# A change to a kernel

A Trainium2 kernel in raw Bass. Each change is traced through the code before it is run; then its result is given, and at the end why.

## The inputs

From the reference program:

~~~python
kernel_name = 'mk_flamingo_gated_d2_seqx_r8_72f58e'
~~~

The reference program's inputs, by name, type and shape:

~~~text
x: float32 [8, 128, 512]
ctx_4096: float32 [8, 128, 512]
mask_SxS2_bk0: bool [128, 128]
g_xattn: float32 [2]
g_ffn: float32 [2]
L0_ffn_lora_A: float32 [8, 16, 512]
L0_ffn_lora_B: float32 [8, 512, 16]
L0_ffn_W: float32 [512, 512]
L0_ffn_bias: float32 [512]
L0_ffn_lora_weights: float32 [8]
L1_xattn_w_q: float32 [512, 512]
L1_xattn_w_k: float32 [128, 512]
L1_xattn_w_v: float32 [128, 512]
L1_xattn_w_out: float32 [512, 512]
L1_ffn_A: float32 [64, 16, 512]
L1_ffn_B: float32 [64, 512, 16]
L1_ffn_Wr: float32 [64, 512]
~~~

## The kernel

This version passes the check below. Parts that the changes do not touch are left out, as marked.

~~~python
from contextlib import ExitStack
import numpy as np
import concourse.bass as bass
from concourse import mybir
F32 = mybir.dt.float32
BF16 = mybir.dt.bfloat16
F32R = mybir.dt.float32r
ALU = mybir.AluOpType
ACT = mybir.ActivationFunctionType
AX = mybir.AxisListType.X
B, S, D = 8, 128, 512
P = 128
C = D // P
PAIRS = B // 2
EPS = 1e-5
DELAYS = 9
TAKEN = -2.0 ** 127
HALF = S // 2
STAND_IN = -1.5 * 2.0 ** 127
FILL = 7
HEADS, GROUPS, DH = 32, 8, 16
HPG = HEADS // GROUPS
PAIRS_G = GROUPS // 2
VW = DH + 1
SLOTS = (0, 1, 0), (0, 0, 1)
TOP_ROW = 3 * 32
STACK = TOP_ROW + 4
EXPERTS, TOPK, RANK = 64, 16, 16
KR = EXPERTS * RANK
KC = KR // P
def transform_matrices():
    t = np.arange(S)
    r = np.arange(S)
    re = r <= HALF
    k = np.where(re, r, r - HALF)
    a = 2 * np.pi * np.outer(k, t) / S
    cos, sin = np.cos(a), np.sin(a)
    sin[HALF] = 0.0
    fa = np.where(re[:, None], cos, -sin)
    w = np.where((k == 0) | (k == HALF), 1.0, 2.0)[:, None] / S
    g1 = np.where(re[:, None], w * cos, -w * sin)
    g2 = np.where(re[:, None], w * sin, w * cos)
    h1 = 0.5 * np.where(re[:, None], w * cos, w * sin)
    h2 = 0.5 * np.where(re[:, None], -w * sin, w * cos)
    h2[0, :] = 0.5
    hr = r < HALF
    kk = np.where(hr, r, r - HALF) + 0.5
    o = 2 * np.pi * np.outer(kk, t) / S
    oc, os = np.cos(o), np.sin(o)
    less_last = np.eye(S)
    less_last[:, S - 1] -= 1.0
    fo = np.where(hr[:, None], oc, -os)
    j1 = (1.0 / S) * np.where(hr[:, None], oc, os)
    j2 = (1.0 / S) * np.where(hr[:, None], -os, oc)
    return {"FA": fa.T, "FL": (fo @ less_last).T, "FO": fo.T,
            "G1": g1, "G2": g2, "H1": h1, "H2": h2, "J1": j1, "J2": j2, "ID": np.eye(S)}
MATS = list(transform_matrices())
def flamingo_kernel(nc, x, ctx_in, mask, mask_t, gates, w_base, lora_a, lora_b, lora_w, bias, wq, wk, wv, wo,
                    moe_a, moe_b, w_router, mats, parity, out):
    with ExitStack() as st:
        def sb(name, shape, dt=F32):
            return st.enter_context(nc.sbuf_tensor(name, shape, dt))
        def sem(name):
            return st.enter_context(nc.semaphore(name))
        def sems(name):
            return [sem(f"{name}{u}") for u in (0, 1)]
        X = sb("X", [P, B, D])
# ... lines 68 to 76 left out
        WQ = sb("WQ", [P, 2, C, D], F32R)
        WK = sb("WK", [P, 2, C, P], F32R)
        WV = sb("WV", [P, 2, C, P], F32R)
        WO = sb("WO", [P, 2, C, D], F32R)
# ... lines 81 to 90 left out
        def sb1(name, shape, dt=F32):
            return early.enter_context(nc.sbuf_tensor(name, shape, dt))
        M = sb1("M", [P, len(MATS), S])
        mat = {n: M[:, k, :] for k, n in enumerate(MATS)}
        W0 = sb1("W0", [P, C, D])
        W0p = sb1("W0p", [P, 2, C, D], F32R)
        xT2 = sb1("xT2", [P, 2, 2, C, P], F32R)
        xn2 = sb1("xn2", [P, 2, D])
        LA = sb1("LA", [P, D])
        LB = sb1("LB", [P, D])
        lw = sb1("lw", [P, 2])
        BI = sb1("BI", [P, D])
        spectra = sb1("spectra", [P, 2, 4, D])
        x_spec = sb1("x_spec", [P, 2, D])
        raw_attn = [sb1(f"raw_attn{n}", [P, C, w])[:] for n, w in enumerate((D, P, P))]
        raw_attn += [raw.rearrange("p (c n) -> p c n", c=C)]
        products = sb1("products", [P, 2, 4, D])
# ... lines 108 to 122 left out
        MA = sb("MA", [P, 2, C, KR], F32R)
        MB = sb("MB", [P, 2, KC, D], F32R)
        WR = sb("WR", [P, 2, C, EXPERTS], F32R)
        cT = sb("cT", [P, C, 2, 2, P], F32R)
        qp = sb("qp", [P, 2, 2, HPG, S], F32R)
        kp = sb("kp", [P, 2, 2, 2, S], F32R)
        kf = sb("kf", [P, 2, 2, S])
        qst = sb("qst", [P, 2, PAIRS_G, D], F32R)
        kst = sb("kst", [P, 2, PAIRS_G, 2, S], F32R)
        vx = sb("vx", [P, 2, GROUPS, VW])
        xT3 = xT.rearrange("p u w c n -> p (u w c n)").rearrange("p (c w u n) -> p c w u n", c=C, w=2, u=2)
        att, aT = xn, xT
        ET = sb("ET", [P, 4, HPG, S])
        mx = sb("mx", [P, 2, 2, PAIRS_G, HPG])
        mT = sb("mT", [HEADS, 2, 2, S], F32R)
        iden = sb("iden", [P, 2, 4 * HPG])
        hg = [ET[:, 2 * u:2 * u + 2, :, :].rearrange("p a h (k r) -> p (a h k) r", r=RANK) for u in (0, 1)]
        hT = [qst[:, u, :, :].rearrange("p a (c n) -> p a c n", n=P).rearrange("p (w a) c n -> p w (a c) n", w=2) for u in (0, 1)]
        rl = ctx_s[:, :, 0:2 * EXPERTS].rearrange("p u (k e) -> p u k e", k=2)
        re, rk, G = (ctx_s[:, :, k * EXPERTS:(k + 1) * EXPERTS] for k in (2, 3, 4))
        rt = ctx_s[:, :, 5 * EXPERTS:5 * EXPERTS + 16].rearrange("p u (k e) -> p u k e", k=2)
        rs = ctx_s[:, :, 5 * EXPERTS + 16:5 * EXPERTS + 20]
        q_turn = nc.dram_tensor("q_turn", (P, 2, 2, HPG * S), F32, kind="Internal").ap()
        k_turn = nc.dram_tensor("k_turn", (P, 2, 2, 2 * S), F32, kind="Internal").ap()
        bank = st.enter_context(nc.psum_tensor("bank", [P, 8, D], F32))
        x_in, ctx_ld = [sem(f"x_in{b}") for b in range(B)], sems("ctx_ld")
        rest_in = sem("rest_in")
        mats_in, gate_in, mask_in = sem("mats_in"), sem("gate_in"), sem("mask_in")
        lora_in = sem("lora_in")
        attn_in, attn_high, x_spec_out = sem("attn_in"), sem("attn_high"), sem("x_spec_out")
        raw_in, raw_scaled, raw_high, raw_split = (sem(n) for n in ("raw_in", "raw_scaled", "raw_high", "raw_split"))
        consts_set, tanh_done, scaled = sem("consts_set"), sem("tanh_done"), sem("scaled")
        ready_bf = sem("ready_bf")
        bn_done = [sem(f"bn_done{p}") for p in range(4)]
        mv_done = [sem(f"mv_done{p}") for p in range(4)]
        stats_done = [sem(f"stats_done{p}") for p in range(4)]
        rstd_done = [sem(f"rstd_done{p}") for p in range(4)]
        normed = [sem(f"normed{p}") for p in range(4)]
        x_new = [sems(f"x_new{p}_") for p in range(4)]
        a_mm, cyc_mm, cT_mm = sem("a_mm"), sem("cyc_mm"), sems("cT_mm")
        half_mm, cyc_twice, half_twice = sems("half_mm"), sems("cyc_twice"), sems("half_twice")
        cyc_out, half_out = sem("cyc_out"), sem("half_out")
        corr_prod, corr_mm = sem("corr_prod"), sem("corr_mm")
        top8, neg_top, less8, next8, ninth_set = (sem(n) for n in ("top8", "neg_top", "less8", "next8", "ninth_set"))
        less9, kept_mask, vals_sub, vals_exp = (sem(n) for n in ("less9", "kept_mask", "vals_sub", "vals_exp"))
        exp_c, vals_sum, inv_sum, w_built = (sem(n) for n in ("exp_c", "vals_sum", "inv_sum", "w_built"))
        wt_mm, wt_out, we_mm, wo_mm, spec_prod, inv_mm = (sem(n) for n in ("wt_mm", "wt_out", "we_mm", "wo_mm", "spec_prod", "inv_mm"))
        lora_mm, lora_folded, w0_high, w0_low = (sem(n) for n in ("lora_mm", "lora_folded", "w0_high", "w0_low"))
        x_bias = sem("x_bias")
        xT_mm = [sem(f"xT_mm{p}") for p in range(4)]
        xT_high = [sem(f"xT_high{p}") for p in range(4)]
        xT_low = [sem(f"xT_low{p}") for p in range(4)]
        y_mm = sem("y_mm")
        cT_high, cT_low, q_mm, q_high, q_low, k_mm, v_mm, k_set, k_high, k_low, v_set = (
            sem(n) for n in ("cT_high", "cT_low", "q_mm", "q_high", "q_low", "k_mm", "v_mm", "k_set", "k_high", "k_low", "v_set"))
        ones_set = sem("ones_set")
        stacked, maxima_in = sems("stacked"), sems("maxima_in")
        q_away, k_away = sem("q_away"), sem("k_away")
        score_mm, row_max, mT_mm, mT_high, mT_low = (sem(n) for n in ("score_mm", "row_max", "mT_mm", "mT_high", "mT_low"))
        less_mm, probs, av_mm = (sem(n) for n in ("less_mm", "probs", "av_mm"))
        inv_den, att_set, aT_mm, aT_high, aT_low, o_mm = (
            sem(n) for n in ("inv_den", "att_set", "aT_mm", "aT_high", "aT_low", "o_mm"))
        r_mm, h_mm, r_top, r_less, r_top2, r_less2, r_neg, r_exp, r_kept, r_sum, r_inv, gate_set = (
            sem(n) for n in ("r_mm", "h_mm", "r_top", "r_less", "r_top2", "r_less2", "r_neg", "r_exp",
                             "r_kept", "r_sum", "r_inv", "gate_set"))
        hg_set, hT_mm, hT_high, hT_low, e_mm, stored = (
            sem(n) for n in ("hg_set", "hT_mm", "hT_high", "hT_low", "e_mm", "stored"))
        attn_weights = (wq, WQ), (wk, WK), (wv, WV), (wo, WO)
        N_ATTN = len(attn_weights)
        staged = [(w_router, WR, None, 1.0)]
        staged += [(moe_a[:, c:c + 2, :], MA[:, :, c:c + 2, :], None, 1.0) for c in range(0, C, 2)]
        staged += [(moe_b[:, c:c + 4, :], MB[:, :, c:c + 4, :], 3, 2.0) for c in range(0, KC, 4)]
        FIRST = {4: (("c", 0), ("c", 1), ("x", 0), ("x", 1)), 5: (("k", 0), ("q", 0), ("q", 1)), 6: (("v", 1),), 7: ()}
        LORA_BANK = 3, 1, 2, 3
        RING, INPUT_BANK, LESS_RING, AV_BANK, SPARE = (0, 1), 2, (3, 4), (5, 6), 7
        TURNED_MAX = INPUT_BANK, SPARE
        STEPS = 2 * GROUPS
        MAX_BANKS = 8
        MAX_RING = *RING, *LESS_RING
        def max_bank(u, n):
            if u == 0 or n < MAX_FIRST:
                return bank[:, MAX_RING[n % 4], :]
            return bank[:, RING[n % 2], :]
        MAX_FIRST = 4
        MAX_STEPS = 0, 1
        MAX_TURN = 3
        AHEAD = {1: ("c", 0), 3: ("x", 0), 4: ("c", 1), 5: ("x", 1), 7: ("q", 0), 9: ("q", 1), 11: ("k", 0), 13: ("v", 1)}
        AHEAD_BANK = {("x", 0): INPUT_BANK, ("x", 1): INPUT_BANK, ("c", 0): INPUT_BANK, ("c", 1): INPUT_BANK,
                      ("q", 0): RING[0], ("q", 1): RING[1], ("k", 0): INPUT_BANK, ("v", 1): RING[1]}
        FIRST_BANK = {**AHEAD_BANK, ("c", 1): RING[1], ("x", 0): RING[0], ("x", 1): LESS_RING[0]}
        def input_bank(pair, item, n):
            first = isinstance(pair, int) and pair == 0
            return bank[:, (FIRST_BANK if first else AHEAD_BANK)[item, n], :]
        block = st.enter_context(nc.Block())
        @block.sync
        def _(sp):
            for u in (0, 1):
                for p in range(4):
                    sp.sem_inc(x_new[p][u], 1)
            sp.dma_start(M[:, 0:2, :], mats[:, 0:2, :]).then_inc(mats_in, 16)
            for u in (0, 1):
                sp.dma_start(ctx_s[:, u, :], ctx_in[u]).then_inc(ctx_ld[u], 16)
                sp.dma_start(X[:, u, :], x[u]).then_inc(x_in[u], 16)
            sp.dma_start(M[:, 2:, :], mats[:, 2:, :]).then_inc(rest_in, 16)
            def both_halves(b, u):
                sp.wait_ge(cyc_out, 2 * b + 2)
                sp.dma_start(B1s[u][HALF + 1:S], B1s[u][1:HALF]).then_inc(cyc_twice[u], 16)
                sp.dma_start(B2s[u][1:HALF], B2s[u][HALF + 1:S]).then_inc(cyc_twice[u], 16)
                sp.dma_start(B2s[u][0:1], ctx_in[b, S - 1:S]).then_inc(cyc_twice[u], 16)
                sp.wait_ge(half_out, 2 * b + 2)
                sp.dma_start(C1s[u][HALF:S], C1s[u][0:HALF]).then_inc(half_twice[u], 16)
                sp.dma_start(C2s[u][0:HALF], C2s[u][HALF:S]).then_inc(half_twice[u], 16)
            both_halves(0, 0)
            sp.dma_start(X[:, 2, :], x[2]).then_inc(x_in[2], 16)
            both_halves(1, 1)
            for b in range(3, B):
                sp.dma_start(X[:, b, :], x[b]).then_inc(x_in[b], 16)
            for tile, src in (W0, w_base), (LA, lora_a), (LB, lora_b), (lw[:, 0:1], lora_w), (BI, bias):
                sp.dma_start(tile[:], src).then_inc(lora_in, 16)
            for tile, src in (mask_u8[:, 0, :], mask), (mask_u8[:, 1, :], mask_t), (par[:], parity):
                sp.dma_start(tile, src).then_inc(mask_in, 16)
            with sp.Fori(0, PAIRS - 1) as i:
                for u in (0, 1):
                    sp.dma_start(ctx_s[:, u, :], ctx_in[2 * i + u + 2]).then_inc(ctx_ld[u], 16)
                for u in (0, 1):
                    both_halves(2 * i + u + 2, u)
            for u in (0, 1):
                sp.dma_start(ctx_s[:, u, :], ctx_in[u]).then_inc(ctx_ld[u], 16)
            def stack(pair, after_group):
                def keys_away():
                    sp.wait_ge(k_low, pair + 1)
                    sp.dma_start(k_turn, kp[:].rearrange("p w u e n -> p w u (e n)").bitcast(F32)).then_inc(k_away, 16)
                if not after_group:
                    keys_away()
                sp.wait_ge(q_low, 2 * pair + 2)
                sp.dma_start(q_turn, qp[:].rearrange("p w u j n -> p w u (j n)").bitcast(F32)).then_inc(q_away, 16)
                if after_group:
                    keys_away()
                sp.wait_ge(q_away, 16 * pair + 16)
                for u in (0, 1):
                    if after_group:
                        after_group(u)
                    for slot, part in enumerate(SLOTS[0]):
                        sp.dma_start(qst[32 * slot:32 * slot + 32, u, :, :].bitcast(F32),
                                     q_turn.rearrange("(r p) w u n -> w u p r n", p=32)[part, u]).then_inc(stacked[u], 16)
                    if u == 0:
                        sp.wait_ge(k_away, 16 * pair + 16)
                    for slot, part in enumerate(SLOTS[1]):
                        sp.dma_start(kst[32 * slot:32 * slot + 32, u, :, :, :].rearrange("p r e n -> p r (e n)").bitcast(F32),
                                     k_turn.rearrange("(r p) w u n -> w u p r n", p=32)[part, u]).then_inc(stacked[u], 16)
            def maxima(i, u):
                sp.wait_ge(mT_low, 2 * i + u + 1)
                for e in (0, 1):
                    for part in (0, 1):
                        row = TOP_ROW + 2 * e + part
                        sp.dma_start(qst[row:row + 1, u, :, :].rearrange("p r (j n) -> p (r j) n", j=HPG).bitcast(F32),
                                     mT[16 * e:16 * e + 16, u, part, :].bitcast(F32)).then_inc(maxima_in[u], 16)
            stack(0, None)
            maxima(0, 0)
            with sp.Fori(0, PAIRS - 1) as i:
                for u in (0, 1):
                    sp.wait_ge(cT_mm[u], i + 1)
                    sp.dma_start(ctx_s[:, u, :], ctx_in[2 * i + u + 2]).then_inc(ctx_ld[u], 16)
                maxima(i, 1)
                stack(i + 1, lambda u: sp.wait_ge(less_mm, STEPS * i + GROUPS * (u + 1)))
                maxima(i + 1, 0)
            maxima(PAIRS - 1, 1)
            with sp.Fori(0, PAIRS) as i:
                for u in (0, 1):
                    sp.wait_ge(x_new[3][u], i + 2)
                    sp.dma_start(out[2 * i + u], X[:, 2 * i + u, :]).then_inc(stored, 16)
            sp.wait_ge(stored, 16 * B)
        @block.gpsimd
        def _(pool):
            g = nc.gpsimd
            g.memset(zero_eps[:, 0:1], 0.0).then_inc(consts_set, 1)
            g.memset(zero_eps[:, 1:2], EPS).then_inc(consts_set, 1)
            g.memset(neg_half[:], -0.5).then_inc(consts_set, 1)
            g.memset(less[:], STAND_IN).then_inc(consts_set, 1)
            g.memset(ninth[:], STAND_IN).then_inc(consts_set, 1)
            pool.wait_ge(consts_set, 5)
            def inverse_std(p, b, u):
                pool.wait_ge(stats_done[p], b + 1)
                pool.wait_ge(consts_set, 5)
                g.tensor_tensor(rstd[:, bass.ds(b, 1)], stats[:, b, 1:2], neg_half[:], ALU.pow).then_inc(rstd_done[p], 1)
            def correlation_products(b, u, i):
                pool.wait_ge(x_spec_out, b + 1)
                pool.wait_ge(cyc_twice[u], 48 * i + 48)
                for n, Bs in enumerate((B1s[u], B2s[u])):
                    g.tensor_tensor(spec[u][n], x_spec[:, u, :], Bs, ALU.mult).then_inc(corr_prod, 1)
            for b in (0, 1):
# ... lines 314 to 316 left out
            for b in range(2, B):
                inverse_std(0, b, b % 2)
            for n, (src, _) in enumerate(attn_weights):
                pool.dma_start(raw_attn[n], src).then_inc(attn_in, 16)
            def split(n):
# ... lines 322 to 325 left out
                pool.dma_start(w, src).then_inc(raw_in, 16)
                scales = sum(x[2] is not None for x in staged[:n])
                pool.wait_ge(raw_in, 16 * (n + 1))
                if gate is not None:
                    g.tensor_scalar(w, w, tg[:, gate:gate + 1], factor, ALU.mult, ALU.mult).then_inc(raw_scaled, 1)
                    pool.wait_ge(raw_scaled, scales + 1)
# ... lines 332 to 334 left out
            pool.wait_ge(tanh_done, 1)
            pool.wait_ge(lora_in, 16 * 5)
            g.tensor_scalar(lw[:, 1:2], lw[:, 0:1], tg[:, 1:2], 2.0, ALU.mult, ALU.mult).then_inc(scaled, 1)
            pool.wait_ge(scaled, 1)
# ... lines 339 to 341 left out
            with pool.Fori(0, PAIRS - 1) as i:
                for u in (0, 1):
                    b = 2 * i + u
                    pool.wait_ge(inv_mm, b + 1)
                    correlation_products(b + 2, u, i + 1)
                    inverse_std(1, b, u)
            pool.wait_ge(attn_in, 16 * N_ATTN)
            g.tensor_scalar(raw_attn[3], raw_attn[3], tg[:, 2:3], 1.0, ALU.mult, ALU.mult).then_inc(scaled, 1)
            for n, (_, parts) in enumerate(attn_weights):
                pool.wait_ge(attn_high, n + 1)
                g.tensor_tensor(parts[:, 1], raw_attn[n], parts[:, 0].bitcast(F32), ALU.subtract).then_inc(raw_split, 1)
# ... lines 353 to 375 left out
        def _(act):
            a = nc.scalar
            act.dma_start(g_in[:], gates).then_inc(gate_in, 16)
            act.dma_start(ident, mats[:, MATS.index("ID"), :]).then_inc(rest_in, 16)
            act.wait_ge(gate_in, 16)
            a.activation(tg[:], g_in[:], ACT.Tanh).then_inc(tanh_done, 1)
            def copy(dst, src):
                return a.activation(dst, src, ACT.Copy)
            def spectra_out(b, u, i):
                k = 4 * u
                act.wait_ge(cyc_mm, b + 1)
                copy(B1s[u][0:HALF + 1], bank[0:HALF + 1, k + 3, :]).then_inc(cyc_out, 1)
                copy(B2s[u][HALF:S], bank[HALF:S, k + 3, :]).then_inc(cyc_out, 1)
                act.wait_ge(half_mm[u], i + 1)
                copy(C1s[u][0:HALF], bank[0:HALF, k + 1, :]).then_inc(half_out, 1)
                copy(C2s[u][HALF:S], bank[HALF:S, k + 1, :]).then_inc(half_out, 1)
                act.wait_ge(a_mm, b + 1)
                copy(x_spec[:, u, :], bank[:, k + 2, :]).then_inc(x_spec_out, 1)
            def weights(b, u):
                k = 4 * u
                act.wait_ge(neg_top, b + 1)
                act.wait_ge(less8, C * b + C)
                for c in range(C):
                    a.activation(expc[:, u, c, :], bank[:, k + 0, c * S:(c + 1) * S], ACT.Exp,
                                 bias=ntop[:, u, c:c + 1]).then_inc(exp_c, 1)
                act.wait_ge(vals_sub, b + 1)
                a.activation(vals[:, u, :, :], vals[:, u, :, :], ACT.Exp).then_inc(vals_exp, 1)
            def weights_turned(b, u):
                act.wait_ge(wt_mm, b + 1)
                copy(wT[:, u, :], bank[:, 4 * u + 2, :]).then_inc(wt_out, 1)
            for u in (0, 1):
                spectra_out(u, u, 0)
# ... lines 408 to 415 left out
            act.wait_ge(scaled, 5)
            for n, (_, parts) in enumerate(attn_weights):
                copy(parts[:, 0], raw_attn[n]).then_inc(attn_high, 1)
            weights(B - 1, 1)
# ... lines 420 to 423 left out
            def ahead_high(pair, item, n):
# ... lines 425 to 436 left out
                elif item == "k":
                    act.wait_ge(k_set, 2 * pair + 2)
                    copy(kp[:, 0, :, :, :], kf[:]).then_inc(k_high, 1)
            def turned_high(b, u):
                act.wait_ge(xT_mm[1], b + 1)
                copy(xT2[:, u, 0, :, :], bank[:, 6 + u, :]).then_inc(xT_high[1], 1)
# ... lines 443 to 451 left out
            def experts_high(b, u):
                act.wait_ge(xT_mm[3], b + 1)
                copy(xT[:, u, 0, :, :], bank[:, 4 * u, :]).then_inc(xT_high[3], 1)
            def router_exp(b, u):
                act.wait_ge(r_neg, b + 1)
                act.wait_ge(r_less, b + 1)
                a.activation(re[:, u, :], bank[:, 4 * u + 1, 0:EXPERTS], ACT.Exp, bias=rs[:, u, 0:1]).then_inc(r_exp, 1)
            def minus_maxima(i, u):
                act.wait_ge(mT_mm, 2 * i + u + 1)
                a.activation(mT[:, u, 0, :], bank[0:HEADS, TURNED_MAX[u], 0:S], ACT.Copy, scale=-1.0).then_inc(mT_high, 1)
            def attention(i, ahead):
                for s in range(STEPS):
                    if s >= 4:
                        act.wait_ge(av_mm, STEPS * i + s - 3)
                    act.wait_ge(less_mm, STEPS * i + s + 1)
                    a.activation(ET[:, s % 4, :, :], bank[:, LESS_RING[s % 2], :], ACT.Exp,
                                 scale=DH ** -0.5).then_inc(probs, 1)
                    if s == MAX_TURN:
                        minus_maxima(i, 1)
                    if ahead and s in AHEAD:
                        ahead_high(i + 1, *AHEAD[s])
                    if s == 12:
                        act.wait_ge(aT_mm, 2 * i + 1)
                        copy(aT[:, 0, 0, :, :], bank[:, SPARE, :]).then_inc(aT_high, 1)
                if not ahead:
                    experts_high(0, 0)
                act.wait_ge(aT_mm, 2 * i + 2)
# ... lines 479 to 488 left out
            def turned_gated_high(b, u):
                for q in (0, 1):
                    act.wait_ge(hT_mm, 2 * b + q + 1)
                    copy(hT[u][:, 0, 4 * q:4 * q + 4, :], bank[:, 4 * u + q, :]).then_inc(hT_high, 1)
# ... lines 493 to 502 left out
        def _(dve):
            v = nc.vector
            def settle():
                v.memset(tick[:], 0.0)
            def token_stats(p, b, u):
                settle()
                v.bn_stats(bn[:, u, :], X[:, b, :]).then_inc(bn_done[p], 1)
                dve.wait_ge(bn_done[p], b + 1)
                settle()
                v.bn_aggr(mv[:, u, :], bn[:, u, :]).then_inc(mv_done[p], 1)
                dve.wait_ge(mv_done[p], b + 1)
                v.tensor_tensor(stats[:, b, :], mv[:, u, :], zero_eps[:], ALU.add).then_inc(stats_done[p], 1)
            def low(dst, whole, high):
                return v.tensor_tensor(dst, whole, high.bitcast(F32), ALU.subtract)
            def normalise(p, b, u):
                dve.wait_ge(rstd_done[p], b + 1)
                v.tensor_scalar((xn2 if p == 1 else xn)[:, u, :], X[:, b, :], stats[:, b, 0:1], rstd[:, bass.ds(b, 1)],
                                ALU.subtract, ALU.mult).then_inc(normed[p], 1)
            dve.wait_ge(consts_set, 5)
            def first_stats(b):
                dve.wait_ge(x_in[b], 16)
                v.bn_stats(bn[:, b % 2, :], X[:, b, :]).then_inc(bn_done[0], 1)
                dve.wait_ge(bn_done[0], b + 1)
                v.bn_aggr(mv[:, b % 2, :], bn[:, b % 2, :]).then_inc(mv_done[0], 1)
                dve.wait_ge(mv_done[0], b + 1)
                v.tensor_tensor(stats[:, b, :], mv[:, b % 2, :], zero_eps[:], ALU.add).then_inc(stats_done[0], 1)
            def pick_nine(b, u):
# ... lines 530 to 534 left out
                dve.wait_ge(top8, C * b + C)
                v.tensor_scalar(ntop[:, u, :], top9[:, u, :, 0], -1.0, None, ALU.mult).then_inc(neg_top, 1)
                for c in range(C):
                    v.match_replace(less[:, u, 0, c, 0:S], top9[:, u, c, 0:8], corr[:, c, :], TAKEN).then_inc(less8, 1)
# ... lines 539 to 548 left out
            def delay_weights(b, u):
# ... lines 550 to 553 left out
                dve.wait_ge(less9, C * b + C)
                v.tensor_scalar(kept[:, u, :, :], less[:, u, 1, :, 0:S], TAKEN, None, ALU.is_equal).then_inc(kept_mask, 1)
                dve.wait_ge(vals_exp, b + 1)
                v.reduce_sum(vsum[:, u, 0, :], vals[:, u, :, :], AX).then_inc(vals_sum, 1)
# ... lines 558 to 565 left out
            def delay_products(b, u, i):
                k = 4 * u
                dve.wait_ge(we_mm, b + 1)
                v.tensor_tensor(spec[u][0], bank[:, k + 3, :], B1s[u], ALU.mult).then_inc(spec_prod, 1)
                v.tensor_tensor(spec[u][1], bank[:, k + 3, :], B2s[u], ALU.mult).then_inc(spec_prod, 1)
                dve.wait_ge(wo_mm, b + 1)
                dve.wait_ge(half_twice[u], 32 * i + 32)
                v.tensor_tensor(spec[u][2], bank[:, k + 1, :], C1s[u], ALU.mult).then_inc(spec_prod, 1)
                v.tensor_tensor(spec[u][3], bank[:, k + 1, :], C2s[u], ALU.mult).then_inc(spec_prod, 1)
            def add_delayed(b, u, i):
                dve.wait_ge(inv_mm, b + 1)
                v.scalar_tensor_tensor(X[:, b, :], bank[:, 4 * u, :], tg[:, 0:1], X[:, b, :],
                                       ALU.mult, ALU.add).then_inc(x_new[0][u], 1)
                dve.wait_ge(x_new[0][u], i + 2)
                token_stats(1, b, u)
            def correlate_step(b, u, i, last_steps=False):
                if not last_steps:
                    normalise(0, b + 2, u)
                delay_products(b, u, i)
                pick_nine(b + 1, 1 - u)
                delay_weights(b + 1, 1 - u)
                add_delayed(b, u, i)
# ... lines 588 to 600 left out
            def fold(c):
                dve.wait_ge(scaled, 3)
                dve.wait_ge(lora_mm, c + 1)
                v.tensor_tensor(W0[:, c, :], bank[:, LORA_BANK[c], :], W0[:, c, :], ALU.add).then_inc(lora_folded, 1)
# ... lines 605 to 610 left out
            add_delayed(B - 1, 1, PAIRS - 1)
            dve.wait_ge(rest_in, 32)
            v.tensor_copy(ident_bf[:], ident).then_inc(ready_bf, 1)
            dve.wait_ge(mask_in, 48)
            v.tensor_scalar(never[:], mask_u8[:], 0.0, TAKEN, ALU.is_equal, ALU.mult).then_inc(ready_bf, 1)
            def turned_low(b, u):
                dve.wait_ge(xT_high[1], b + 1)
                low(xT2[:, u, 1, :, :], bank[:, 6 + u, :], xT2[:, u, 0, :, :]).then_inc(xT_low[1], 1)
            def add_feed_forward(b, u, i):
                dve.wait_ge(x_bias, b + 1)
                dve.wait_ge(y_mm, b + 1)
                v.tensor_tensor(X[:, b, :], bank[:, 4 + u, :], x_plus_bias[u], ALU.add).then_inc(x_new[1][u], 1)
                dve.wait_ge(x_new[1][u], i + 2)
                token_stats(2, b, u)
            def ahead_low(pair, item, n):
# ... lines 626 to 632 left out
                elif item == "q":
                    dve.wait_ge(q_high, 4 * pair + 2 * n + 2)
                    js = slice(2 * n, 2 * n + 2)
                    for u in (0, 1):
                        last = low(qp[:, 1, u, js, :], o.rearrange("p (j u n) -> p j u n", j=2, u=2)[:, :, u, :],
                                   qp[:, 0, u, js, :])
                    last.then_inc(q_low, 1)
                elif item == "k":
                    dve.wait_ge(k_mm, pair + 1)
# ... lines 642 to 645 left out
                    dve.wait_ge(k_high, pair + 1)
                    low(kp[:, 1, :, :, :], kf[:], kp[:, 0, :, :, :]).then_inc(k_low, 1)
            def values(pair, u):
                dve.wait_ge(v_mm, 2 * pair + u + 1)
                v.tensor_copy(vx[:, u, :, 0:DH], bank[:, AHEAD_BANK["kv"[u], u], (2 + u) * S:(3 + u) * S]
                              .rearrange("p (g w) -> p g w", w=DH)).then_inc(v_set, 1)
            turned_low(0, 0)
            for u in (0, 1):
# ... lines 654 to 675 left out
            def experts_low(b, u):
                dve.wait_ge(xT_high[3], b + 1)
                low(xT[:, u, 1, :, :], bank[:, 4 * u, :], xT[:, u, 0, :, :]).then_inc(xT_low[3], 1)
            def choose_experts(b, u):
# ... lines 680 to 683 left out
                dve.wait_ge(r_top, b + 1)
                v.tensor_scalar(rs[:, u, 0:1], rt[:, u, 0, 0:1], -1.0, None, ALU.mult).then_inc(r_neg, 1)
                v.match_replace(rl[:, u, 0, :], rt[:, u, 0, :], s, TAKEN).then_inc(r_less, 1)
                dve.wait_ge(r_less, b + 1)
# ... lines 688 to 700 left out
                dve.wait_ge(r_inv, b + 1)
                v.tensor_scalar(G[:, u, :], rk[:, u, :], rs[:, u, 2:3], None, ALU.mult).then_inc(gate_set, 1)
                dve.wait_ge(gate_set, b + 1)
            def gated(b, u):
                for q in (0, 1):
                    dve.wait_ge(h_mm, 2 * b + q + 1)
                    v.tensor_tensor(hg[u][:, 32 * q:32 * q + 32, :],
                                    bank[:, 4 * u + 2 + q, :].rearrange("p (k r) -> p k r", r=RANK),
                                    G[:, u, 32 * q:32 * q + 32].unsqueeze(2).broadcast_to([P, 32, RANK]),
                                    ALU.mult).then_inc(hg_set, 1)
            def attended(b, u, half):
                m = bank[:, AV_BANK[half], 0:4 * HPG * VW].rearrange("p (h w) -> p h w", w=VW)
                dve.wait_ge(av_mm, GROUPS * b + 4 * half + 4)
                v.reciprocal(iden[:, half, :], m[:, :, DH]).then_inc(inv_den, 1)
                dve.wait_ge(inv_den, 2 * b + half + 1)
                o = att[:, u, half * 256:(half + 1) * 256].rearrange("p (h w) -> p h w", w=DH)
                v.tensor_tensor(o, m[:, :, 0:DH], iden[:, half, :].unsqueeze(2).broadcast_to([P, 4 * HPG, DH]),
                                ALU.mult).then_inc(att_set, 1)
            def attention_low(i, u):
                dve.wait_ge(aT_high, 2 * i + u + 1)
                low(aT[:, u, 1, :, :], bank[:, SPARE, :], aT[:, u, 0, :, :]).then_inc(aT_low, 1)
            def add_attention(i, u):
                b = 2 * i + u
                dve.wait_ge(o_mm, b + 1)
                v.tensor_tensor(X[:, b, :], bank[:, SPARE, :], X[:, b, :], ALU.add).then_inc(x_new[2][u], 1)
            def row_maxima(b, u, banks):
                for n in banks:
                    half, r = n // 4, n % 4
                    dve.wait_ge(score_mm, MAX_BANKS * b + n + 1)
                    v.reduce_max(mx[:, u, :, r, 2 * half:2 * half + 2].rearrange("p e j -> p j e"),
                                 max_bank(u, n).rearrange("p (j e s) -> p j e s", j=2, e=2), AX).then_inc(row_max, 1)
            def maxima_low(b, u):
                dve.wait_ge(mT_high, b + 1)
                v.scalar_tensor_tensor(mT[:, u, 1, :], bank[0:HEADS, TURNED_MAX[u], 0:S], -1.0, mT[:, u, 0, :].bitcast(F32),
                                       ALU.mult, ALU.subtract).then_inc(mT_low, 1)
            def attention(i, ahead):
                row_maxima(2 * i + 1, 1, range(MAX_FIRST))
                if ahead:
                    for u in (0, 1):
                        normalise(2, 2 * i + 2 + u, u)
                for s in range(STEPS):
                    if s in MAX_STEPS:
                        row_maxima(2 * i + 1, 1, range(MAX_FIRST + 2 * s, MAX_FIRST + 2 * s + 2))
                    if s == MAX_TURN:
                        maxima_low(2 * i + 1, 1)
                    if ahead and s in AHEAD:
                        ahead_low(i + 1, *AHEAD[s])
                    if not ahead and s == 2:
                        for u in (0, 1):
                            token_stats(3, u, u)
# ... lines 751 to 754 left out
                    if s == 15:
                        add_attention(i, 0)
                        if not ahead:
                            normalise(3, 0, 0)
                attended(2 * i + 1, 1, 1)
                if not ahead:
                    experts_low(0, 0)
                if ahead:
# ... lines 763 to 772 left out
                add_attention(i, 1)
                if not ahead:
                    gated(0, 0)
                    experts_low(1, 1)
# ... lines 777 to 781 left out
            def turned_gated_low(b, u):
                for q in (0, 1):
                    dve.wait_ge(hT_high, 2 * b + q + 1)
                    low(hT[u][:, 1, 4 * q:4 * q + 4, :], bank[:, 4 * u + q, :], hT[u][:, 0, 4 * q:4 * q + 4, :]).then_inc(hT_low, 1)
            def add_experts(b, u):
                dve.wait_ge(e_mm, b + 1)
                v.tensor_tensor(X[:, b, :], bank[:, 4 * u + 2, :], X[:, b, :], ALU.add).then_inc(x_new[3][u], 1)
            def experts_step(b, u, last_steps=False):
                if not last_steps:
                    token_stats(3, b + 2, u)
                turned_gated_low(b, u)
                if not last_steps:
                    normalise(3, b + 2, u)
                choose_experts(b + 1, 1 - u)
                gated(b + 1, 1 - u)
                if not last_steps:
                    experts_low(b + 2, u)
                add_experts(b, u)
# ... lines 800 to 807 left out
        def _(pe):
            t = nc.tensor
            def mm(o, l, r, start=True, stop=True):
                return t.matmul(o, l, r, start=start, stop=stop)
            def mm3(o, l, r, start=True, stop=True):
                mm(o, l[0], r[0], start, False)
                mm(o, l[0], r[1], False, False)
                return mm(o, l[1], r[0], False, stop)
            def transposes(o, src):
                for c in range(C):
                    last = t.transpose(o[:, c * P:(c + 1) * P], src[:, c * P:(c + 1) * P], ident)
                return last
            pe.wait_ge(mats_in, 16)
            def spectra(b, u, i, read=None):
                k, c_in = 4 * u, ctx_s[:, u, :]
                pe.wait_ge(ctx_ld[u], 16 * i + 16)
                if read is not None:
                    pe.wait_ge(spec_prod, read)
                mm(bank[:, k + 3, :], mat["FA"], c_in).then_inc(cyc_mm, 1)
                mm(bank[:, k + 1, :], mat["FL"], c_in).then_inc(half_mm[u], 1)
                pe.wait_ge(normed[0], b + 1)
                mm(bank[:, k + 2, :], mat["FA"], xn[:, u, :]).then_inc(a_mm, 1)
            def correlate(b, u, i):
                pe.wait_ge(x_new[0][u], i + 1)
                pe.wait_ge(corr_prod, 2 * b + 2)
                for c in range(C):
                    cs = slice(c * P, (c + 1) * P)
                    mm(bank[:, 4 * u, cs], spec[u][0][:, cs], mat["G1"], stop=False)
                    last = mm(bank[:, 4 * u, cs], spec[u][1][:, cs], mat["G2"], start=False)
                last.then_inc(corr_mm, 1)
            def weight_spectra(b, u):
                k = 4 * u
                pe.wait_ge(w_built, C * b + C)
                pe.wait_ge(x_spec_out, b + 1)
                for c in range(C):
                    last = t.transpose(bank[:, k + 2, c * P:(c + 1) * P], wts[:, u, c, :], ident)
                last.then_inc(wt_mm, 1)
                pe.wait_ge(cyc_out, 2 * b + 2)
                pe.wait_ge(half_out, 2 * b + 2)
                pe.wait_ge(wt_out, b + 1)
                mm(bank[:, k + 3, :], mat["FA"], wT[:, u, :]).then_inc(we_mm, 1)
                mm(bank[:, k + 1, :], mat["FO"], wT[:, u, :]).then_inc(wo_mm, 1)
            def delayed_sum(b, u):
                for n, name in enumerate(("H1", "H2", "J1", "J2")):
                    pe.wait_ge(spec_prod, 4 * b + n + 1)
                    last = mm(bank[:, 4 * u, :], mat[name], spec[u][n], start=n == 0, stop=n == 3)
                last.then_inc(inv_mm, 1)
            def correlate_step(b, u, i, last_steps=False):
                weight_spectra(b, u)
                correlate(b + 1, 1 - u, i + u)
                if not last_steps:
                    spectra(b + 2, u, i + 1, read=4 * b + 4)
                delayed_sum(b, u)
            for u in (0, 1):
                spectra(u, u, 0)
            pe.wait_ge(rest_in, 32)
            correlate(0, 0, 0)
            with pe.Fori(0, PAIRS - 1) as i:
                for u in (0, 1):
                    correlate_step(2 * i + u, u, i)
            correlate_step(B - 2, 0, PAIRS - 1, last_steps=True)
            pe.wait_ge(lora_in, 16 * 5)
            pe.wait_ge(scaled, 3)
            def low_rank(c):
                mm(bank[:, LORA_BANK[c], :], LA[:, c * P:(c + 1) * P], LB[:]).then_inc(lora_mm, 1)
# ... lines 873 to 878 left out
            def turned(b, u):
                pe.wait_ge(normed[1], b + 1)
                transposes(bank[:, 6 + u, :], xn2[:, u, :]).then_inc(xT_mm[1], 1)
            def feed_forward(b, u, i):
                pe.wait_ge(x_new[1][u], i + 1)
                pe.wait_ge(xT_low[1], b + 1)
                for c in range(C):
                    last = mm3(bank[:, 4 + u, :], [xT2[:, u, w, c, :] for w in (0, 1)],
                               [W0p[:, w, c, :] for w in (0, 1)], c == 0, c == C - 1)
                last.then_inc(y_mm, 1)
# ... lines 889 to 891 left out
            def ahead_mm(pair, item, n, after_maxima=None):
                o = input_bank(pair, item, n)
                if item == "x":
                    pe.wait_ge(normed[2], 2 * pair + n + 1)
                    if after_maxima is not None:
                        pe.wait_ge(cT_low, 2 * pair + n + 1)
                    transposes(o, xn[:, n, :]).then_inc(xT_mm[2], 1)
                elif item == "c":
                    pe.wait_ge(ctx_ld[n], 16 * pair + 16 * PAIRS + 16)
                    if after_maxima is not None and n == 1:
                        pe.wait_ge(xT_low[2], 2 * pair + 1)
                    elif after_maxima is not None:
                        pe.wait_ge(mT_low, after_maxima)
                    transposes(o, ctx_s[:, n, :]).then_inc(cT_mm[n], 1)
                elif item == "q":
                    pe.wait_ge(xT_low[2], 2 * pair + 2)
                    if n == 1:
                        pe.wait_ge(cT_low, 2 * pair + 2)
                    for j in (0, 1):
                        js = slice((2 * n + j) * P, (2 * n + j + 1) * P)
                        for c in range(C):
                            last = mm3(o[:, j * 2 * S:(j + 1) * 2 * S], [WQ[:, w, c, js] for w in (0, 1)],
                                       [xT3[:, c, w, :, :] for w in (0, 1)], c == 0, c == C - 1)
                    last.then_inc(q_mm, 1)
                elif item == "k":
                    pe.wait_ge(cT_low, 2 * pair + 2)
                    values_mm(o, 0)
                    for c in range(C):
                        last = mm3(o[:, 0:2 * S], [WK[:, w, c, :] for w in (0, 1)], [cT[:, c, w, :, :] for w in (0, 1)],
                                   c == 0, c == C - 1)
                    last.then_inc(k_mm, 1)
                elif item == "v":
                    pe.wait_ge(q_low, 2 * pair + 2)
                    values_mm(o, 1)
            def values_mm(o, u):
                for c in range(C):
                    last = mm3(o[:, (2 + u) * S:(3 + u) * S], [cT[:, c, w, u, :] for w in (0, 1)],
                               [WV[:, w, c, :] for w in (0, 1)], c == 0, c == C - 1)
                last.then_inc(v_mm, 1)
            with pe.Fori(0, PAIRS // 2) as i:
                for u in (0, 1):
                    turned(2 * i + u + 1, 1 - u)
                    feed_forward(2 * i + u, u, i)
            pe.wait_ge(raw_split, N_ATTN)
            for b in range(B // 2, B):
                if b + 1 < B:
                    turned(b + 1, 1 - b % 2)
                feed_forward(b, b % 2, b // 2)
                for item in FIRST[b]:
                    ahead_mm(0, *item)
            pe.wait_ge(ready_bf, 2)
            pe.wait_ge(ones_set, 6)
            attn_rows = slice(0, STACK)
            def scores_for_max(i, u, banks):
                b = 2 * i + u
                for n in banks:
                    half, r = n // 4, n % 4
                    o = max_bank(u, n)
                    if n == 0:
                        pe.wait_ge(stacked[u], 16 * 6 * i + 16 * 6)
                    if n == 1 and u == 0:
                        pe.wait_ge(v_set, b + 2)
                    if n >= 4:
                        pe.wait_ge(row_max, MAX_BANKS * b + n - (3 if u == 0 or n < 6 else 1))
                    elif u == 1:
                        pe.wait_ge(row_max, MAX_BANKS * b)
                    mm(o, ident_bf[:], never[:, 0, :].unsqueeze(1).broadcast_to([P, 4, S]), stop=False)
                    for jl in (0, 1):
                        j = 2 * half + jl
                        last = mm(o[:, jl * 256:(jl + 1) * 256], qst[0:TOP_ROW, u, r, j * P:(j + 1) * P],
                                  kst[0:TOP_ROW, u, r, :, :], False, jl == 1)
                    last.then_inc(score_mm, 1)
            def turned_maxima(i, u):
                b = 2 * i + u
                if u == 1:
                    pe.wait_ge(x_new[2][1], i + 1)
                pe.wait_ge(row_max, MAX_BANKS * b + MAX_BANKS)
                t.transpose(bank[0:HEADS, TURNED_MAX[u], 0:S],
                            mx[:, u, :, :, :].rearrange("p e r j -> p (e r j)"), ident).then_inc(mT_mm, 1)
            def scores_less_max(i, s):
                u, g = s // GROUPS, s % GROUPS
                o = bank[:, LESS_RING[s % 2], :]
                if g == 0:
                    pe.wait_ge(maxima_in[u], 64 * i + 64)
                if s >= 2:
                    pe.wait_ge(probs, STEPS * i + s - 1)
                else:
                    pe.wait_ge(row_max, MAX_BANKS * (2 * i + 1) + 3 + s)
                mm(o, ident_bf[:], never[:, 1, :].unsqueeze(1).broadcast_to([P, HPG, S]), stop=False)
                mm(o, kst[attn_rows, u, g // 2, g % 2, :], qst[attn_rows, u, g // 2, :], False, True).then_inc(less_mm, 1)
            def attend(i, s):
                u, g = s // GROUPS, s % GROUPS
                if u == 1 and g % 4 == 0:
                    pe.wait_ge(att_set, 4 * i + 1 + g // 4)
                pe.wait_ge(probs, STEPS * i + s + 1)
                for j in range(HPG):
                    at = (g % 4 * HPG + j) * VW
                    last = mm(bank[:, AV_BANK[g // 4], at:at + VW], ET[:, s % 4, j, :], vx[:, u, g, :])
                last.then_inc(av_mm, 1)
            def turned_attention(i, u):
                pe.wait_ge(att_set, 4 * i + 2 * u + 2)
                if u == 0:
                    pe.wait_ge(mT_low, 2 * i + 2)
                else:
                    pe.wait_ge(x_new[2][0], i + 2)
                transposes(bank[:, SPARE, :], att[:, u, :]).then_inc(aT_mm, 1)
            def output_projection(i, u, chunks=range(C)):
                pe.wait_ge(aT_low, 2 * i + u + 1)
                for c in chunks:
                    last = mm3(bank[:, SPARE, :], [aT[:, u, w, c, :] for w in (0, 1)], [WO[:, w, c, :] for w in (0, 1)],
                               c == 0, c == C - 1)
                if C - 1 in chunks:
                    last.then_inc(o_mm, 1)
            def turned_input(b, u):
                pe.wait_ge(normed[3], b + 1)
                transposes(bank[:, 4 * u, :], xn[:, u, :]).then_inc(xT_mm[3], 1)
            def router_mm(b, u):
                pe.wait_ge(xT_low[3], b + 1)
                for c in range(C):
                    last = mm3(bank[:, 4 * u + 1, 0:EXPERTS], [xT[:, u, w, c, :] for w in (0, 1)],
                               [WR[:, w, c, :] for w in (0, 1)], c == 0, c == C - 1)
                last.then_inc(r_mm, 1)
            def experts_in(b, u, i):
                pe.wait_ge(x_new[3][u], i + 1)
                for q in (0, 1):
                    for c in range(C):
                        last = mm3(bank[:, 4 * u + 2 + q, :], [xT[:, u, w, c, :] for w in (0, 1)],
                                   [MA[:, w, c, q * D:(q + 1) * D] for w in (0, 1)], c == 0, c == C - 1)
                    last.then_inc(h_mm, 1)
            def attention(i, ahead):
                scores_for_max(i, 1, range(MAX_FIRST))
                for s in range(STEPS):
                    if s in MAX_STEPS:
                        scores_for_max(i, 1, range(MAX_FIRST + 2 * s, MAX_FIRST + 2 * s + 2))
                    scores_less_max(i, s)
                    if s >= 2:
                        attend(i, s - 2)
                    if s == MAX_TURN:
                        turned_maxima(i, 1)
                    if ahead and s in AHEAD:
                        ahead_mm(i + 1, *AHEAD[s], after_maxima=2 * i + 1)
                    if s == 11:
                        turned_attention(i, 0)
                    if s == 14:
                        output_projection(i, 0)
                attend(i, STEPS - 2)
                attend(i, STEPS - 1)
                if ahead:
                    scores_for_max(i + 1, 0, (0, 1, 2))
# ... lines 1041 to 1052 left out
                output_projection(i, 1, range(C // 2, C))
                if not ahead:
                    experts_in(0, 0, 0)
                    turned_input(1, 1)
# ... lines 1057 to 1061 left out
            def turned_gated(b, u):
                hf = hg[u].rearrange("p k r -> p (k r)")
                for q in (0, 1):
                    pe.wait_ge(hg_set, 2 * b + q + 1)
                    transposes(bank[:, 4 * u + q, :], hf[:, q * D:(q + 1) * D]).then_inc(hT_mm, 1)
            def experts_out(b, u):
                for c in range(KC):
                    if c % C == 0:
                        pe.wait_ge(hT_low, 2 * b + c // C + 1)
                    last = mm3(bank[:, 4 * u + 2, :], [hT[u][:, w, c, :] for w in (0, 1)], [MB[:, w, c, :] for w in (0, 1)],
                               c == 0, c == KC - 1)
                last.then_inc(e_mm, 1)
            def experts_step(b, u, i, last_steps=False):
                turned_gated(b, u)
                router_mm(b + 1, 1 - u)
                experts_in(b + 1, 1 - u, i + u)
                if not last_steps:
                    pe.wait_ge(hT_low, 2 * b + 2)
                    turned_input(b + 2, u)
                experts_out(b, u)
# ... lines 1082 to 1088 left out
def kernel(x, ctx_4096, mask_SxS2_bk0, g_xattn, g_ffn, L0_ffn_lora_A, L0_ffn_lora_B, L0_ffn_W, L0_ffn_bias,
# ... lines 1090 to 1093 left out
    def rows_by_chunk(w):
        return w.reshape(-1, P, w.shape[-1]).transpose(1, 0, 2)
    asnp = np.asarray
    g_x, g_f = asnp(g_xattn), asnp(g_ffn)
    gates = np.broadcast_to(np.stack([g_x[0], g_f[0], g_x[1], g_f[1]]), (P, 4))
    wq = asnp(L1_xattn_w_q).reshape(GROUPS, HPG, DH, D).transpose(1, 0, 2, 3).reshape(D, D).T
    m = transform_matrices()
    rows, r = np.arange(P) // DH % 2, np.arange(P) - TOP_ROW
    arrays = {
# ... lines 1103 to 1112 left out
        "w_router": rows_by_chunk(asnp(L1_ffn_Wr).T),
        "mats": np.stack([m[n] for n in MATS], 1).astype(np.float32),
        "parity": np.stack([rows == 0, rows == 1, r // 2 == 0, r // 2 == 1], 1).astype(np.float32),
    }
    nc = bacc.Bacc("TRN2", target_bir_lowering=False, num_devices=1)
    ins, args = {}, []
    for name, a in arrays.items():
        a = np.ascontiguousarray(a)
        ins[f"in_{name}"] = a
        args.append(nc.dram_tensor(f"in_{name}", a.shape, mybir.dt.from_np(a.dtype), kind="ExternalInput").ap())
    out = nc.dram_tensor("out", (B, S, D), F32, kind="ExternalOutput").ap()
# ... lines 1124 to 1127 left out
~~~

## The check

Each version is built for the chip and then run in the instruction-level simulator with its race detector on. The run must end, and the outputs must be finite and agree with the reference within bounds. A version can fail by a data race, a semaphore race, a deadlock, NaN or inf, wrong values, a read of memory that it has not written, or a refusal by the build. The simulator fills memory that was never written with NaN and refuses most reads of bytes that still belong to an earlier tile.

## Change 1, to the kernel above

~~~diff
--- before.py
+++ after.py
@@ -208,7 +208,7 @@
         MAX_TURN = 3
         AHEAD = {1: ("c", 0), 3: ("x", 0), 4: ("c", 1), 5: ("x", 1), 7: ("q", 0), 9: ("q", 1), 11: ("k", 0), 13: ("v", 1)}
         AHEAD_BANK = {("x", 0): INPUT_BANK, ("x", 1): INPUT_BANK, ("c", 0): INPUT_BANK, ("c", 1): INPUT_BANK,
-                      ("q", 0): RING[0], ("q", 1): RING[1], ("k", 0): INPUT_BANK, ("v", 1): RING[1]}
+                      ("q", 0): RING[0], ("q", 1): RING[1], ("k", 0): INPUT_BANK, ("v", 1): INPUT_BANK}
         FIRST_BANK = {**AHEAD_BANK, ("c", 1): RING[1], ("x", 0): RING[0], ("x", 1): LESS_RING[0]}
         def input_bank(pair, item, n):
             first = isinstance(pair, int) and pair == 0
@@ -248,28 +248,20 @@
                     both_halves(2 * i + u + 2, u)
             for u in (0, 1):
                 sp.dma_start(ctx_s[:, u, :], ctx_in[u]).then_inc(ctx_ld[u], 16)
-            def stack(pair, after_group):
-                def keys_away():
-                    sp.wait_ge(k_low, pair + 1)
-                    sp.dma_start(k_turn, kp[:].rearrange("p w u e n -> p w u (e n)").bitcast(F32)).then_inc(k_away, 16)
-                if not after_group:
-                    keys_away()
+            def keys_away(pair):
+                sp.wait_ge(k_low, pair + 1)
+                sp.dma_start(k_turn, kp[:].rearrange("p w u e n -> p w u (e n)").bitcast(F32)).then_inc(k_away, 16)
+            def queries_away(pair):
                 sp.wait_ge(q_low, 2 * pair + 2)
                 sp.dma_start(q_turn, qp[:].rearrange("p w u j n -> p w u (j n)").bitcast(F32)).then_inc(q_away, 16)
-                if after_group:
-                    keys_away()
-                sp.wait_ge(q_away, 16 * pair + 16)
-                for u in (0, 1):
-                    if after_group:
-                        after_group(u)
-                    for slot, part in enumerate(SLOTS[0]):
-                        sp.dma_start(qst[32 * slot:32 * slot + 32, u, :, :].bitcast(F32),
-                                     q_turn.rearrange("(r p) w u n -> w u p r n", p=32)[part, u]).then_inc(stacked[u], 16)
-                    if u == 0:
-                        sp.wait_ge(k_away, 16 * pair + 16)
-                    for slot, part in enumerate(SLOTS[1]):
-                        sp.dma_start(kst[32 * slot:32 * slot + 32, u, :, :, :].rearrange("p r e n -> p r (e n)").bitcast(F32),
-                                     k_turn.rearrange("(r p) w u n -> w u p r n", p=32)[part, u]).then_inc(stacked[u], 16)
+            def stack_keys(u):
+                for slot, part in enumerate(SLOTS[1]):
+                    sp.dma_start(kst[32 * slot:32 * slot + 32, u, :, :, :].rearrange("p r e n -> p r (e n)").bitcast(F32),
+                                 k_turn.rearrange("(r p) w u n -> w u p r n", p=32)[part, u]).then_inc(stacked[u], 16)
+            def stack_queries(u):
+                for slot, part in enumerate(SLOTS[0]):
+                    sp.dma_start(qst[32 * slot:32 * slot + 32, u, :, :].bitcast(F32),
+                                 q_turn.rearrange("(r p) w u n -> w u p r n", p=32)[part, u]).then_inc(stacked[u], 16)
             def maxima(i, u):
                 sp.wait_ge(mT_low, 2 * i + u + 1)
                 for e in (0, 1):
@@ -277,14 +269,29 @@
                         row = TOP_ROW + 2 * e + part
                         sp.dma_start(qst[row:row + 1, u, :, :].rearrange("p r (j n) -> p (r j) n", j=HPG).bitcast(F32),
                                      mT[16 * e:16 * e + 16, u, part, :].bitcast(F32)).then_inc(maxima_in[u], 16)
-            stack(0, None)
+            keys_away(0)
+            sp.wait_ge(k_away, 16)
+            for u in (0, 1):
+                stack_keys(u)
+            queries_away(0)
+            sp.wait_ge(q_away, 16)
+            for u in (0, 1):
+                stack_queries(u)
             maxima(0, 0)
             with sp.Fori(0, PAIRS - 1) as i:
                 for u in (0, 1):
                     sp.wait_ge(cT_mm[u], i + 1)
                     sp.dma_start(ctx_s[:, u, :], ctx_in[2 * i + u + 2]).then_inc(ctx_ld[u], 16)
                 maxima(i, 1)
-                stack(i + 1, lambda u: sp.wait_ge(less_mm, STEPS * i + GROUPS * (u + 1)))
+                queries_away(i + 1)
+                keys_away(i + 1)
+                sp.wait_ge(q_away, 16 * (i + 1) + 16)
+                for u in (0, 1):
+                    sp.wait_ge(less_mm, STEPS * i + GROUPS * (u + 1))
+                    stack_queries(u)
+                    if u == 0:
+                        sp.wait_ge(k_away, 16 * (i + 1) + 16)
+                    stack_keys(u)
                 maxima(i + 1, 0)
             maxima(PAIRS - 1, 1)
             with sp.Fori(0, PAIRS) as i:
@@ -921,7 +928,7 @@
                                    c == 0, c == C - 1)
                     last.then_inc(k_mm, 1)
                 elif item == "v":
-                    pe.wait_ge(q_low, 2 * pair + 2)
+                    pe.wait_ge(v_set, 2 * pair + 1)
                     values_mm(o, 1)
             def values_mm(o, u):
                 for c in range(C):
@@ -949,8 +956,6 @@
                     o = max_bank(u, n)
                     if n == 0:
                         pe.wait_ge(stacked[u], 16 * 6 * i + 16 * 6)
-                    if n == 1 and u == 0:
-                        pe.wait_ge(v_set, b + 2)
                     if n >= 4:
                         pe.wait_ge(row_max, MAX_BANKS * b + n - (3 if u == 0 or n < 6 else 1))
                     elif u == 1:
~~~

### Trace

1. The diff, in order:
   - `AHEAD_BANK["v", 1]` goes from `RING[1]` (bank 1) to `INPUT_BANK` (bank 2). `FIRST_BANK` copies it, so pair 0 moves too.
   - On sync, `stack` is split into `keys_away`, `queries_away`, `stack_keys` and `stack_queries` (semaphores `k_away`, `q_away`, `stacked`; buffers `k_turn`, `q_turn`, `kst`, `qst`).
   - Pair 0 now stacks keys before queries. The loop body spells out the steady order.
   - On the tensor queue, item "v" waits `v_set >= 2 * pair + 1` instead of `q_low >= 2 * pair + 2`.
   - `scores_for_max` loses `pe.wait_ge(v_set, b + 2)` at n = 1, u = 0.

2. Bank 2, columns. Item "k" writes keys to `o[:, 0:2 * S]` (0 to 255) and values 0 to `o[:, 2S:3S]` (256 to 383). Item "v" writes `o[:, 3S:4S]` (384 to 511). All fit in 512 fp32, one bank. `values` reads through `AHEAD_BANK["kv"[u], u]`, so the reader moves to bank 2 with the writer, including pair 0.

3. Do the accumulation flags hurt? The Trainium skill's PSUM page says that a first matmul clears the written-bits of the whole bank over the quadrants it writes, but not the data. Item "v" opens its group after "k" and values 0 have closed theirs, and only reads of those columns remain. Data survives, and no earlier group resumes.

4. Does "v" write bank 2 while the Vector engine reads it? The same page makes that a collision even in disjoint columns. The new wait asks for 1 at pair 0, 3 at pair 1 and 7 at pair 3, which is `values(pair, 0)`. Each pair adds two to `v_set`, so values 1 of the previous pair cannot meet it. The key reads feeding `k_set` lie in left-out lines of `ahead_low`. ScalarE's `k_high` reads `kf` in SBUF, so it is no party to the bank.

5. Could the new wait deadlock? Item "v" is issued at s = 13, "k" at s = 11. If `values(i + 1, 0)` ran after the Vector engine's s loop, that loop would need `o_mm` from a tensor queue stopped at s = 13. The calls of `values` are left out. `vx[:, 0]` is already free at s = 11: group 7 of u = 0 was attended at s = 9, and `k_mm` follows it on the tensor queue. Nothing printed forces the late position, and no cycle follows from printed lines. At pair 0, "k" comes after feed-forward 5 and "v" after 6, likewise with no printed cycle.

6. The dropped `q_low` wait protected bank 1 from "v" after "q" 1. "v" no longer writes bank 1. Its operands are `cT` and `WV`, and "k" earlier on this queue already waited `cT_low >= 2 * pair + 2`. Closed.

7. Who now protects banks 0 and 1 at the maximum scores? For n = 0 the tensor queue waits `stacked[0] >= 96 * i + 96`: three query and three key DMAs of 16. The query DMAs come after `q_away`, after `q_low`, after ScalarE's `q_high`. Both reads of the query banks are over. With "v" gone, bank 1 needs nothing more.

8. Did the removed `v_set` wait also cover `vx`? `attend` waits `probs`, from `less_mm`, from `maxima_in`, from `mT_low`, a Vector instruction after the row maxima. ScalarE and VectorE queues are strict FIFO in the Trainium skill's PSUM page, and `low(...)` with only `last.then_inc(q_low, 1)` shows a later increment standing for earlier writes. `values` before the row maxima closes it; its exact call is left out. For overwriting `vx[:, 1]`, the final `attended` waits for all 16 groups of the pair.

9. Next writer of bank 2: `turned_maxima(i, 0)` with `TURNED_MAX[0] = INPUT_BANK`. It waits `row_max >= 8 * b + 8`, which covers the Vector read of values 1 if that precedes the maxima. "c" 0 of the next pair waits `mT_low`, which is later still.

10. Did the removed wait cover another bank at pair 0? n = 2 writes bank 3, last holding "x" 1, read before the queries. n = 3 writes bank 4, where `feed_forward(6, 0, 3)` left its sum for `add_feed_forward`. `stacked` comes from the queries after feed-forward 5. Feed-forward 7 waits `x_new[1][1] >= 4` (an add of 5) and `xT_low[1] >= 8`; neither printed wait names the add of 6. `pe.wait_ge(ones_set, 6)` stands before the scores, but its producer is left out, as is the Vector order there. The printed lines neither prove nor refute this edge.

11. Sync at pair 0: `keys_away(0)` waits `k_low >= 1`, then `k_away >= 16`, then key DMAs put 48 on each `stacked[u]`. Queries add 48, making 96. Only the full 96 is awaited, so the skill's warning about partial DMA counts does not bite. `kst` is written sooner, but "k" is already after feed-forward 5 on the tensor queue and has no reader before 96.

12. Steady sync, i = 0: queries away, keys away, `q_away >= 32`, `less_mm >= 8`, `qst` u = 0, `k_away >= 32`, `kst` u = 0, `less_mm >= 16`, then u = 1. At i = 2 the targets are 64, and `less_mm` 40 and 48. This is the old order with the same waits, so overwrites of `qst` and `kst` stay behind their last score.

13. Weighing. The sync rewrite keeps its counts, and the bank move carries its reader along. The riskiest new access is "v" in bank 2, closed by `pe.wait_ge(v_set, 2 * pair + 1)` as far as printed. The open risk is bank 4 at n = 3 of pair 0, which would be a data race if `ones_set` does not cover it; a smaller one is a hang over where values 0 is taken. No printed line completes a failure, so the forecast is a pass with moderate confidence.

Verdict before the run: it passes the check (chance of passing: 57 in 100).

### Result

The version failed with a data race.

~~~text
PsumBankConflict: PSUM bank conflict (core 0): PE WRITE(bank) and the earlier DVE READ(bank) both use PSUM bank 4, partitions 0-31, and nothing orders them: the earlier instruction is DVE instruction #431 and engine PE is only synchronized with DVE instructions through #430.
Prior Instruction I-1549 : DVE TensorTensor wait:S[y_mm]>=7 out=[dt.float32@X_set+3072:[[4096, 128], [1, 512]]] in=[dt.float32@bank_set+2048:[[4096, 128], [1, 512]], dt.float32@spectra_set:[[4096, 128], [1, 512]]] op=AluOpType.add  update:S[x_new1_0]++1
Current Instruction I-2560 :  PE Matmult out=[dt.float32@bank_set+2048:[[4096, 128], [1, 512]]] in=[dt.bfloat16@never_set:[[256, 128], [0, 4], [1, 128]], dt.bfloat16@ident_bf_set:[[128, 128], [1, 128]]] start_tensor_calc=True stop_tensor_calc=False tile_size=(128, 128) tile_position=(0, 0) 
~~~

## Why change 1 failed

Another version passed the same check. Against the failing version (the hunks that bear on the fault; 7 others are left out):

~~~diff
--- before.py
+++ after.py
@@ -956,6 +948,8 @@
                     o = max_bank(u, n)
                     if n == 0:
                         pe.wait_ge(stacked[u], 16 * 6 * i + 16 * 6)
+                    if n == 1 and u == 0:
+                        pe.wait_ge(v_set, b + 2)
                     if n >= 4:
                         pe.wait_ge(row_max, MAX_BANKS * b + n - (3 if u == 0 or n < 6 else 1))
                     elif u == 1:
~~~

The message names the pair. The write goes to `bank_set+2048`; 2048 / 512 = bank 4, and `max_bank(0, 3)` gives `MAX_RING[3]` = 4. So I-2560 is the opening `never` matmul of `scores_for_max(0, 0, ...)` at n = 3. The read, I-1549, waits `y_mm` >= 7 and increments `x_new1_0`: `add_feed_forward(6, 0, ...)` reading `bank[:, 4 + u, :]`, also bank 4.

The tensor engine's waits reach Vector instruction #430; the add is #431. `feed_forward(7, 1, 3)` waits only `xT_low[1]` >= 8 and `x_new[1][1]` >= 4, the add of token block 5. Which wait reaches #430 is not named; likely `xT_low[1]`.

In the passing kernel `pe.wait_ge(v_set, b + 2)` at n = 1 asks for 2, reached by `values(0, 1)`. That copy likely follows the add on the in-order Vector queue, so its completion also vouched for bank 4. Change 1 removed it. The hunk shown restores it: a cure, since a completion increment really orders the pair.

The deciding rule, in the message and the Trainium skill's PSUM page, is that two engines may not access one bank and quadrant at once. On a chip an overlap would raise a collision and could corrupt data; how often timing allows it is not run.

The trace in hindsight. Step 10 reached the exact pair and then left it undecided: "The printed lines neither prove nor refute this edge." Step 13 turned that into a pass because "No printed line completes a failure". It assumed that `ones_set`, or some unprinted order, covered the add.

The printed code pointed the other way. `FIRST` puts "k" and "q" after feed-forward 5 and only "v" after feed-forward 6. So the `q_low` and `k_low` behind `stacked` have no need of the add of 6, while `v_set` >= 2 depends on work issued after feed-forward 6. The removed line was the one printed wait with that reach, and its neighbours named no replacement. An access with no printed ordering, created by deleting a wait, should have ranked above the pass.

Step 7 reviewed only banks 0 and 1, of which the moved item had used bank 1; step 10 widened it rightly. Step 13 called "v" in bank 2 the riskiest new access, but the one that failed was the unchanged write to bank 4 at n = 3, which had lost its wait. The counts in steps 11 and 12 (96; 64, 40, 48) recount correctly.

To carry over. When a wait is removed because its named buffer moved to another PSUM bank, list every bank the following matmuls write and find, for each, a remaining wait that covers its last reader. An in-order engine's late increment may have been protecting other banks too.
